# A change to a kernel

A Trainium2 kernel in Tile for eight cores. Each change is traced through the code before it is run; then its result is given, and at the end why.

## The inputs

From the reference program:

~~~python
kernel_name = 'mk_metaformer_d1_conv_nchw2048_r4_c02cf1'
_drawn_inputs = setup_float32
def setup_float32(seed: int=0):
    np.random.seed(seed)
    _w = jnp.asarray
    def _rec_inputs():
        import jax
        import jax.numpy as jnp
        _gk = jax.random.key(0)
        x = -0.0002221 + 1 * jax.random.normal(jax.random.fold_in(_gk, 1), (16, 512, 24, 8), jnp.float32)
        return x
    x = _rec_inputs()
    def _L0_conv_setup():
        import jax, jax.numpy as jnp
        from jax import lax
        import numpy as np
        B, C, H, W = (16, 512, 24, 8)
        CR = C // 8
        key = jax.random.key(0)
        k1, k2, k3, k4 = jax.random.split(key, 4)
        x = jax.random.normal(k1, (B, C, H, W), dtype=jnp.float32)
        fc1_w = jax.random.normal(k2, (CR, C), dtype=jnp.float32) * (1.0 / np.sqrt(C))
        fc2_w = jax.random.normal(k3, (C, CR), dtype=jnp.float32) * (1.0 / np.sqrt(CR))
        sa_w = jax.random.normal(k4, (1, 2, 7, 7), dtype=jnp.float32) * 0.1
        return {'x': x, 'fc1_w': fc1_w, 'fc2_w': fc2_w, 'sa_w': sa_w}
    _L0_conv_all = _L0_conv_setup()
    _L0_conv_in = {k: v for k, v in _L0_conv_all.items() if k in ('fc1_w', 'fc2_w', 'sa_w')}
    del _L0_conv_all
    def _L0_ffn_setup():
        import jax, jax.numpy as jnp
        import numpy as np
        EPS = 1e-05
        def _bitlinear(x, w):
            rms = jax.lax.rsqrt(jnp.maximum(jnp.mean(w * w), EPS))
            w_quant = jnp.clip(jnp.round(w * rms), -1.0, 1.0) / rms
            w_quant = jax.lax.stop_gradient(w_quant - w) + w
            scale = 127.0 / jnp.maximum(jnp.max(jnp.abs(x), axis=-1, keepdims=True), EPS)
            x_quant = jnp.clip(jnp.round(x * scale), -128.0, 127.0) / scale
            x_quant = jax.lax.stop_gradient(x_quant - x) + x
            return jnp.einsum('bsd,fd->bsf', x_quant, w_quant)
        key = jax.random.key(0)
        k1, k2, k3 = jax.random.split(key, 3)
        n_embd, d_ff = (512, 2048)
        B, S = (4, 512)
        x = jax.random.normal(k1, (B, S, n_embd), dtype=jnp.float32)
        w1 = jax.random.normal(k2, (d_ff, n_embd), dtype=jnp.float32) * 0.02
        w2 = jax.random.normal(k3, (n_embd, d_ff), dtype=jnp.float32) * 0.02
        return {'x': x, 'w1': w1, 'w2': w2}
    _L0_ffn_all = _L0_ffn_setup()
    _L0_ffn_in = {k: v for k, v in _L0_ffn_all.items() if k in ('w1', 'w2')}
    del _L0_ffn_all
    return {'x': x, 'L0_conv_fc1_w': _L0_conv_in['fc1_w'], 'L0_conv_fc2_w': _L0_conv_in['fc2_w'], 'L0_conv_sa_w': _L0_conv_in['sa_w'], 'L0_ffn_w1': _L0_ffn_in['w1'], 'L0_ffn_w2': _L0_ffn_in['w2']}
def setup_float32(seed=0):
    import zlib
    import numpy as np
    out = dict(_drawn_inputs(seed))
    spreads = {}
    factors = {}
    for name, (base, spread) in spreads.items():
        noise = np.random.default_rng([zlib.crc32(name.encode()), seed]).standard_normal(out[name].shape)
        drawn = base * np.exp(spread * noise) if base else spread * noise
        out[name] = jnp.asarray(drawn.astype(out[name].dtype))
    for name, factor in factors.items():
        out[name] = (out[name] * factor).astype(out[name].dtype)
    return out
def setup_inputs():
    return {k: jnp.asarray(v).astype(jnp.bfloat16) for k, v in setup_float32(0).items()}
~~~

## The kernel

This version passes the check below. Lines that stand in the diff are not repeated here, as marked.

~~~python
import concourse.bass as bass
from concourse import mybir
from concourse.libnrt import (
    PhysicalAddress,
    get_dma_mask_from_physical,
    logical_to_physical_core_id,
)
from concourse.masks import make_identity
F32 = mybir.dt.float32
BF = mybir.dt.bfloat16
FP16 = mybir.dt.float16
ALU = mybir.AluOpType
ACT = mybir.ActivationFunctionType
AX = mybir.AxisListType
MAGIC = 1536.0
MESH = ("core_a", "core_b", "hbm")
PIECES = {0: [(0, 0, 128), (1, 0, 64)], 1: [(1, 64, 128), (2, 0, 128)]}
def input_shard_spec():
    return {
        "x": (MESH, None, None, None),
        "L0_ffn_w1": (MESH, None),
        "L0_ffn_w2": (None, MESH),
    }
def kernel(tc, ins, outs):
    nc = tc.nc
    x, fc1, fc2, saw = ins["x"], ins["L0_conv_fc1_w"], ins["L0_conv_fc2_w"], ins["L0_conv_sa_w"]
# ... lines 27 to 32 stand in the diff
        tc.psum_pool(name="ps", bufs=1) as pp,
    ):
        def psA(shape, dt, name):
# ... lines 36 to 51 stand in the diff
        w2r = sb([128, 4, 256], BF, "w2r")
# ... lines 53 to 83 stand in the diff
                        base=-95, pattern=[[1, 96]], channel_multiplier=1)
        sel = sb([128, 3, 2], BF, "sel")
        V.memset(sel[:], 0.0)
        V.memset(sel[:, 0, 0:1], 1.0)
# ... lines 88 to 169 stand in the diff
        fc1T = sb([128, 4, 64], BF, "fc1T")
        S.copy(fc1T[:], pt[:])
        pt = psT([64, 4, 128], BF, "fc2p")
        for j in range(4):
# ... lines 174 to 390 stand in the diff
~~~

## The check

Each version is built for the chip and then run in the instruction-level simulator with its race detector on. The run must end, and the outputs must be finite and agree with the reference within bounds. A version can fail by a data race, a semaphore race, a deadlock, NaN or inf, wrong values, a read of memory that it has not written, or a refusal by the build. The simulator fills memory that was never written with NaN and refuses most reads of bytes that still belong to an earlier tile. Tile gives a tile its slot at its first write; tiles of one tag take their slots in the order in which the code first writes them, while other ready work may be reordered; a deadlock over slots is found when the kernel is built.

## Change 1, to the kernel above

~~~diff
--- before.py
+++ after.py
@@ -27,6 +27,7 @@
     w1, w2 = ins["L0_ffn_w1"], ins["L0_ffn_w2"]
     out = outs[0]
     V, S, T, G, SY = nc.vector, nc.scalar, nc.tensor, nc.gpsimd, nc.sync
+    ET = mybir.EngineType
     with (
         tc.sbuf_pool(name="const", bufs=1) as cp,
         tc.tile_pool(name="dram", bufs=1, space=bass.MemoryType.DRAM) as dp,
@@ -36,16 +37,14 @@
             return pp.tile(shape, dt, tag="A", bufs=4, name=name)
         def psT(shape, dt, name):
             return pp.tile(shape, dt, tag="T", bufs=2, name=name)
-        def psB(shape, dt, name):
-            return pp.tile(shape, dt, tag="B", bufs=1, name=name)
         def psM(shape, dt, name):
-            return pp.tile(shape, dt, tag="M", bufs=1, name=name)
+            return pp.tile(shape, dt, tag="M", bufs=2, name=name)
         def sb(shape, dt, name):
             return cp.tile(shape, dt, name=name, tag=name, bufs=1)
-        sumall = sb([1, 8, 2], F32, "sumall")
+        sumall = [sb([1, 8, 2], F32, f"sumall{k}") for k in range(2)]
         w1all = sb([128, 8, 4, 256], BF, "w1all")
         w2all = sb([128, 8, 2, 512], BF, "w2all")
-        gath = [sb([128, 8, 768], BF, "gath0"), sb([128, 8, 384], BF, "gath1a"), sb([128, 8, 384], BF, "gath1b")]
+        gath = [sb([128, 8, 384], BF, f"gath{k}") for k in range(4)]
         xs = sb([128, 2, 4, 192], BF, "xs")
         xv = x.rearrange("b (p j) h w -> p b j (h w)", j=4)
         w1r = sb([128, 2, 512], BF, "w1r")
@@ -53,31 +52,34 @@
         fc1r = sb([64, 512], BF, "fc1r")
         fc2r = sb([128, 4, 64], BF, "fc2r")
         pad = sb([94, 15], BF, "pad")
-        V.memset(pad[:], 0.0)
+        SY.dma_start(out=xs[:, 0], in_=xv[:, 0])
         S.dma_start(out=w1r[:], in_=w1.rearrange("(i p) c -> p i c", i=2))
-        SY.dma_start(out=w2r[:], in_=w2.rearrange("(p j) f -> p j f", j=4))
-        S.dma_start(out=xs[:, 0], in_=xv[:, 0])
         SY.dma_start(out=xs[:, 1], in_=xv[:, 1])
-        for ch in range(2):
-            G.dma_start(out=pad[ch * 47 + 20:ch * 47 + 27, 4:11], in_=saw[0, ch])
-        S.dma_start(out=fc1r[:], in_=fc1[:, :])
+        S.dma_start(out=w2r[:], in_=w2.rearrange("(p j) f -> p j f", j=4))
+        SY.dma_start(out=fc1r[:], in_=fc1[:, :])
         SY.dma_start(out=fc2r[:], in_=fc2.rearrange("(p j) r -> p j r", j=4))
         cc_cm = tc.collective(
             replica_groups=[list(range(8))],
-            shared_outs=[sumall[:], w1all[:], w2all[:], *[g[:] for g in gath]], sems=6)
+            shared_outs=[*[t[:] for t in sumall], w1all[:], w2all[:], *[g[:] for g in gath]], sems=8)
         cc = cc_cm.__enter__()
+        ms_cm = tc.manual_schedule(engines={ET.PE, ET.DVE, ET.Activation, ET.Pool})
+        ms_cm.__enter__()
+        V.memset(pad[:], 0.0)
+        warm = sb([128, 1], F32, "warm")
+        V.memset(warm[:], 0.0)
+        S.activation(warm[:], warm[:], ACT.Gelu)
+        idb = sb([128, 128], BF, "idb")
+        make_identity(nc, idb[:])
+        for ch in range(2):
+            G.dma_start(out=pad[ch * 47 + 20:ch * 47 + 27, 4:11], in_=saw[0, ch])
         ones = sb([128, 128], F32, "ones")
         V.memset(ones[:], 1.0)
         nhalf = sb([128, 1], F32, "nhalf")
         V.memset(nhalf[:], -0.5)
-        phalf = sb([128, 2], F32, "phalf")
+        phalf = sb([128, 1], F32, "phalf")
         V.memset(phalf[:], 0.5)
-        idf = sb([128, 128], F32, "idf")
-        make_identity(nc, idf[:])
-        idb = sb([128, 128], BF, "idb")
-        V.tensor_copy(idb[:], idf[:])
         idh = sb([128, 128], FP16, "idh")
-        V.tensor_copy(idh[:], idf[:])
+        make_identity(nc, idh[:])
         rev = sb([96, 96], BF, "rev")
         G.memset(rev[:], 0.0)
         G.affine_select(out=rev[:], in_=rev[:], compare_op=ALU.not_equal, fill=1.0,
@@ -88,82 +90,303 @@
         V.memset(sel[0:64, 1, 0:1], 1.0)
         V.memset(sel[64:128, 1, 1:2], 1.0)
         V.memset(sel[:, 2, 1:2], 1.0)
+        NP = 47 * 15
+        pd = dp.tile([94, 15], BF, name="pd")
+        SY.dma_start(out=pd[:], in_=pad[:])
+        traw = []
+        for hf in range(2):
+            t = sb([96, 2, 360], BF, f"thalf{hf}")
+            for ch in range(2):
+                src = pd[0:1, 0:1]
+                src = bass.AP(tensor=src.tensor, offset=src.offset + ch * NP + hf * 12 * 15,
+                              ap=[[15, 12], [1, 8], [1, 353]])
+                SY.dma_start(out=t[:, ch, 0:353], in_=src)
+            traw.append(t)
+        xt = [sb([128, 512], BF, f"xt{c}") for c in range(3)]
+        xn = [sb([128, 512], BF, f"xn{c}") for c in range(3)]
+        px, stt, mv, rs1 = {}, {}, {}, {}
+        pT = [pp.tile([128, 2, 384], BF, tag="A", bufs=4, name=f"xnT{h}") for h in range(2)]
+        def x_transposes(c, psl, v):
+            if c not in px:
+                px[c] = psT([128, 512], BF, "xp")
+            for j in range(4):
+                T.transpose(px[c][psl, j * 128:(j + 1) * 128], v[:, j, :], idb[:])
+        def ln1_stats(c):
+            st = sb([128, 6], F32, f"st{c}")
+            V.bn_stats(st[:], px[c][:])
+            S.copy(xt[c][:], px[c][:])
+            m = mv[c] = sb([128, 2], F32, f"mv{c}")
+            V.bn_aggr(m[:], st[:])
+            V.tensor_scalar(out=m[:, 1:2], in0=m[:, 1:2], scalar1=1e-6, scalar2=None, op0=ALU.add)
+            rs1[c] = sb([128, 1], F32, f"rs{c}")
+            G.tensor_tensor(out=rs1[c][:], in0=m[:, 1:2], in1=nhalf[:], op=ALU.pow)
+        def ln1_apply(c):
+            V.tensor_scalar(out=xn[c][:], in0=xt[c][:], scalar1=mv[c][:, 0:1], scalar2=rs1[c][:],
+                            op0=ALU.subtract, op1=ALU.mult)
+        def ln1_transposes(c):
+            for j in range(4):
+                T.transpose(pT[j // 2][:, j % 2, c * 128:(c + 1) * 128], xn[c][:, j * 128:(j + 1) * 128], idb[:])
         ssum = sb([128, 2], F32, "ssum")
-        sq = sb([128, 1024], BF, "sq")
-        S.activation(sq[:], w1r[:].rearrange("p i c -> p (i c)"), ACT.Square, accum_out=ssum[:, 0:1])
-        sq2 = sb([128, 1024], BF, "sq2")
-        w2f = w2r[:].rearrange("p i c -> p (i c)")
-        V.scalar_tensor_tensor(out=sq2[:], in0=w2f, scalar=1.0, in1=w2f, op0=ALU.mult, op1=ALU.mult,
-                               accum_out=ssum[:, 1:2])
-        pm = psM([1, 2], F32, "pm_sum")
-        T.matmul(pm[:], lhsT=ones[:, 0:1], rhs=ssum[:], start=True, stop=True)
-        mysum = sb([1, 2], F32, "mysum")
-        V.tensor_copy(mysum[:], pm[:])
-        inc = cc.remote_dma_broadcast_einops(sumall[:], mysum[:], remote_sem=cc.sems[0], repeat="R p f -> S p R f")
-        cc.wait_inc(cc.sems[0], inc, acquire=[sumall[:]])
-        def tok_views(c):
+        mysum = sb([1, 2, 2], F32, "mysum")
+        def gram(blocks, k):
+            pm = psM([128, 128], F32, "pm_gram")
+            for n, blk in enumerate(blocks):
+                T.matmul(pm[:], lhsT=blk, rhs=blk, start=(n == 0), stop=(n == len(blocks) - 1))
+            junk = sb([128, 128], F32, f"gjunk{k}")
+            V.tensor_tensor_reduce(out=junk[:], in0=pm[:], in1=idb[:], scale=1.0, scalar=0.0,
+                                   op0=ALU.mult, op1=ALU.add, accum_out=ssum[:, k:k + 1])
+        def send_sum(k):
+            pm = psM([1, 2], F32, "pm_sum")
+            for n in range(2):
+                T.matmul(pm[:, n:n + 1], lhsT=ones[:, 0:1], rhs=ssum[:, k:k + 1], start=True, stop=True)
+            V.tensor_copy(mysum[:, k, :], pm[:])
+            inc = cc.remote_dma_broadcast_einops(sumall[k][:], mysum[:, k, :], remote_sem=cc.sems[k],
+                                                 repeat="R p f -> S p R f")
+            cc.wait_inc(cc.sems[k], inc, acquire=[sumall[k][:]])
+        th = [sb([128, 1], F32, f"th{k}") for k in range(2)]
+        def threshold(k):
+            pm = psM([128, 16], F32, "pm_bc")
+            T.matmul(pm[:], lhsT=ones[0:1, :], rhs=sumall[k][:].rearrange("o r k -> o (r k)"), start=True, stop=True)
+            gg = sb([128, 1], F32, f"gg{k}")
+            V.tensor_reduce(gg[:], pm[:], axis=AX.X, op=ALU.add)
+            V.tensor_scalar(out=gg[:], in0=gg[:], scalar1=0.125 / (2048 * 512), scalar2=0.25e-5, op0=ALU.mult, op1=ALU.max)
+            G.tensor_tensor(out=th[k][:], in0=gg[:], in1=phalf[:], op=ALU.pow)
+        def ternary(k, wt, allt):
+            sh = list(wt.shape)
+            pos = sb(sh, BF, f"wpos{k}")
+            neg = sb(sh, BF, f"wneg{k}")
+            q = sb(sh, BF, f"wq{k}")
+            V.tensor_scalar(out=pos[:], in0=wt[:], scalar1=th[k][:], scalar2=None, op0=ALU.is_gt)
+            V.tensor_scalar(out=neg[:], in0=wt[:], scalar1=-1.0, scalar2=th[k][:], op0=ALU.mult, op1=ALU.is_gt)
+            V.tensor_tensor(out=q[:], in0=pos[:], in1=neg[:], op=ALU.subtract)
+            fl = allt[:].rearrange("p r a b -> p r (a b)")
+            inc = cc.remote_dma_broadcast_einops(fl, q[:].rearrange("p a b -> p (a b)"),
+                                                 remote_sem=cc.sems[2 + k], repeat="R p f -> S p R f")
+            cc.wait_inc(cc.sems[2 + k], inc, acquire=[allt[:]])
+        thalf = []
+        def conv_compact():
+            for hf in range(2):
+                tcmp = sb([96, 2, 24, 8], BF, f"tcmp{hf}")
+                S.copy(tcmp[:], traw[hf][:].rearrange("p c (h w) -> p c h w", w=15)[:, :, :, 0:8])
+                thalf.append(tcmp[:].rearrange("p c h w -> p c (h w)"))
+        tz = {}
+        TZ = {"A": (0, 0, 0, 128, 0), "B": (0, 0, 128, 64, 0), "C": (1, 64, 0, 64, 64), "D": (1, 0, 64, 128, 64)}
+        for name in "ABCD":
+            tz[name] = sb([128, 2, 256], BF, f"tz{name}")
+            V.memset(tz[name][:, :, 192 * (1 - TZ[name][0]):192 * (1 - TZ[name][0]) + 64], 0.0)
+        def toeplitz(name):
+            b, prow, t0, nt, c0 = TZ[name]
+            pt = psT([128, 2, 192], BF, "tzp")
+            for ch in range(2):
+                for hf in range(2):
+                    T.matmul(
+                        pt[prow:prow + nt, ch, 96 * (1 - hf):96 * (1 - hf) + 96],
+                        lhsT=thalf[hf][:, ch, t0:t0 + nt], rhs=rev[:], is_transpose=True)
+            S.copy(tz[name][prow:prow + nt, :, c0:c0 + 192], pt[prow:prow + nt, :, :])
+        x1 = [sb([128, 512], BF, f"x1_{c}") for c in range(3)]
+        xsum = [sb([128, 1], F32, f"xsum{c}") for c in range(3)]
+        yy = [sb([128, 512], BF, f"yy_{c}") for c in range(3)]
+        xnT = sb([128, 4, 384], BF, "xnT")
+        pool = [sb([128, 4, 2], BF, f"pool{b}") for b in range(2)]
+        hs = [sb([64, 1], BF, f"hs{b}") for b in range(2)]
+        tca = [sb([128, 512], BF, f"tca{b}") for b in range(2)]
+        cak2 = [sb([128, 4], BF, f"cak2{b}") for b in range(2)]
+        ssb = [sb([128, 2, 2], BF, f"ssb{b}") for b in range(2)]
+        tg = [sb([128, 2], F32, f"tg{b}") for b in range(2)]
+        pca = {}
+        def at_avg(b):
+            bs = slice(b * 192, (b + 1) * 192)
+            pv = psM([128, 4], F32, "pm_avg")
+            cs = [c for c, _, _ in PIECES[b]]
+            for j in range(4):
+                for n, c in enumerate(cs):
+                    T.matmul(pv[:, j:j + 1], lhsT=xn[c][:, j * 128:(j + 1) * 128], rhs=sel[:, c, b:b + 1],
+                             start=(n == 0), stop=(n == len(cs) - 1))
+            S.mul(pool[b][:, :, 0], pv[:], 1.0 / 192.0)
+            for h in range(2):
+                S.copy(xnT[:, 2 * h:2 * h + 2, bs], pT[h][:, :, bs])
+        def at_max(b):
+            bs = slice(b * 192, (b + 1) * 192)
+            for h in range(2):
+                V.tensor_reduce(pool[b][:, 2 * h:2 * h + 2, 1], pT[h][:, :, bs], axis=AX.X, op=ALU.max)
+        def at_fc(b):
+            ph = psM([64, 2], F32, "pm_h")
+            for j in range(4):
+                T.matmul(ph[:], lhsT=fc1T[:, j, :], rhs=pool[b][:, j, :], start=(j == 0), stop=(j == 3))
+            hr = sb([64, 2], F32, f"hr{b}")
+            V.tensor_scalar(out=hr[:], in0=ph[:], scalar1=0.0, scalar2=0.0, op0=ALU.max, op1=ALU.add, accum_out=hs[b][:])
+            pc = pca[b] = psA([128, 512], F32, "pca")
+            T.matmul(pc[:], lhsT=hs[b][:].to_broadcast([64, 128]), rhs=fc2T[:], start=True, stop=True)
+            pk = psM([128, 4], F32, "pm_col")
+            for j in range(4):
+                T.matmul(pk[:, j:j + 1], lhsT=fc2T[:, j * 128:(j + 1) * 128], rhs=hs[b][:], start=True, stop=True)
+            S.activation(tca[b][:], pc[:], ACT.Tanh, scale=0.5)
+            cak = sb([128, 4], F32, f"cak{b}")
+            S.activation(cak[:], pk[:], ACT.Tanh, scale=0.5)
+            return cak
+        def at_gain(b, cak):
+            V.tensor_scalar(out=tca[b][:], in0=tca[b][:], scalar1=1.0, scalar2=None, op0=ALU.add)
+            V.tensor_scalar(out=cak2[b][:], in0=cak[:], scalar1=0.5 / 512, scalar2=0.5 / 512, op0=ALU.mult, op1=ALU.add)
+        def at_mean(b):
+            psv = psM([128, 2], F32, "pm_sv")
+            if b == 0:
+                cols = [(0, 0, 128), (1, 128, 192)]
+            else:
+                cols = [(0, 128, 256), (1, 256, 384)]
+            for n, k0, k1_ in cols:
+                for j in range(4):
+                    T.matmul(psv[0:k1_ - k0, n:n + 1], lhsT=xnT[:, j, k0:k1_], rhs=cak2[b][:, j:j + 1], start=(j == 0), stop=(j == 3))
+            for n, k0, k1_ in cols:
+                S.copy(ssb[b][0:k1_ - k0, 0, n:n + 1], psv[0:k1_ - k0, n:n + 1])
+        def at_y(b):
+            for n, (c, p0, p1) in enumerate(PIECES[b]):
+                V.tensor_tensor_reduce(out=yy[c][p0:p1, :], in0=tca[b][p0:p1, :], in1=xn[c][p0:p1, :], scale=0.5,
+                                       scalar=-3.0e38, op0=ALU.mult, op1=ALU.max,
+                                       accum_out=ssb[b][p0:p1, 1, n:n + 1])
+        def at_conv(b):
+            pg = psM([128, 2], F32, "pm_g")
+            for n in range(2):
+                k = 0
+                for ch in range(2):
+                    for pn, (tn, (c, p0, p1)) in enumerate(zip("AB" if b == 0 else "CD", PIECES[b])):
+                        T.matmul(pg[:, n:n + 1], lhsT=tz[tn][p0:p1, ch, n * 128:(n + 1) * 128],
+                                 rhs=ssb[b][p0:p1, ch, pn:pn + 1], start=(k == 0), stop=(k == 3))
+                        k += 1
+            S.activation(tg[b][:], pg[:], ACT.Tanh, scale=0.5)
+        def at_gate(b):
+            V.tensor_scalar(out=tg[b][:], in0=tg[b][:], scalar1=0.5, scalar2=0.5, op0=ALU.mult, op1=ALU.add)
+        def at_out(b, n):
+            c, p0, p1 = PIECES[b][n]
+            V.scalar_tensor_tensor(out=x1[c][p0:p1, :], in0=yy[c][p0:p1, :], scalar=tg[b][p0:p1, n:n + 1],
+                                   in1=xt[c][p0:p1, :], op0=ALU.mult, op1=ALU.add, accum_out=xsum[c][p0:p1, :])
+        w1v = w1all[:].rearrange("p r j f -> p j r f")
+        q1T = [sb([128, 4, 128], BF, f"q1T{c}") for c in range(3)]
+        q2T = [sb([128, 16, 128], BF, f"q2T{c}") for c in range(3)]
+        k1 = [sb([128, 1], F32, f"k1{c}") for c in range(3)]
+        hm = [sb([128, 8], F32, f"hm{c}") for c in range(3)]
+        hh = [sb([128, 2048], BF, f"h{c}") for c in range(3)]
+        hx = [sb([128, 2, 512], BF, f"hx{c}") for c in range(3)]
+        def norm2(c):
+            xc = sb([128, 512], BF, f"xc{c}")
+            V.tensor_scalar(out=xc[:], in0=x1[c][:], scalar1=512.0, scalar2=xsum[c][:], op0=ALU.mult, op1=ALU.subtract)
+            sqc = sb([128, 512], BF, f"sqc{c}")
+            vs = sb([128, 2], F32, f"vs{c}")
+            S.activation(sqc[:], xc[:], ACT.Square, scale=1.0 / 512.0, accum_out=vs[:, 0:1])
+            am = sb([128, 4], F32, f"am{c}")
+            V.tensor_reduce(am[:, 0:1], xc[:], axis=AX.X, op=ALU.max, apply_absolute_value=True)
+            V.tensor_scalar(out=am[:, 1:2], in0=am[:, 0:1], scalar1=512.0 * 1e-5 * (1e-5 ** 0.5), scalar2=1.0 / 127.0,
+                            op0=ALU.max, op1=ALU.mult)
+            V.reciprocal(am[:, 2:3], am[:, 1:2])
+            q1 = sb([128, 512], FP16, f"q1{c}")
+            V.tensor_scalar(out=q1[:], in0=xc[:], scalar1=am[:, 2:3], scalar2=MAGIC, op0=ALU.mult, op1=ALU.add)
+            V.tensor_scalar(out=vs[:, 1:2], in0=vs[:, 0:1], scalar1=1.0 / 512.0, scalar2=1e-5, op0=ALU.mult, op1=ALU.add)
+            rs = sb([128, 1], F32, f"rs2{c}")
+            G.tensor_tensor(out=rs[:], in0=vs[:, 1:2], in1=nhalf[:], op=ALU.pow)
+            return q1, am, rs
+        def q1_transposes(c, q1):
+            pq = psT([128, 4, 128], FP16, "q1p")
+            for j in range(4):
+                T.transpose(pq[:, j, :], q1[:, j * 128:(j + 1) * 128], idh[:])
+            S.activation(q1T[c][:], pq[:], ACT.Copy, bias=-MAGIC)
+        def k1_scale(c, am, rs):
+            V.tensor_scalar(out=am[:, 3:4], in0=am[:, 1:2], scalar1=rs[:], scalar2=2.0 / 512.0, op0=ALU.mult, op1=ALU.mult)
+            V.tensor_scalar(out=k1[c][:], in0=am[:, 3:4], scalar1=th[0][:], scalar2=None, op0=ALU.mult)
+        def mm1_group(c, n):
+            pa = psA([128, 512], F32, "pa")
+            for j in range(4):
+                T.matmul(pa[:], lhsT=q1T[c][:, j, :], rhs=w1v[:, j, 2 * n:2 * n + 2, :], start=(j == 0), stop=(j == 3))
+            S.activation(hh[c][:, n * 512:(n + 1) * 512], pa[:], ACT.Gelu, scale=k1[c][:])
+        def hmax(c, n):
+            h, t = hh[c], hx[c]
+            if n == 1:
+                G.tensor_tensor(out=t[:, 0, :], in0=h[:, 0:512], in1=h[:, 512:1024], op=ALU.abs_max)
+            elif n == 2:
+                G.tensor_tensor(out=t[:, 1, :], in0=t[:, 0, :], in1=h[:, 1024:1536], op=ALU.abs_max)
+            elif n == 3:
+                V.tensor_reduce(hm[c][:, 0:1], t[:, 1, :], axis=AX.X, op=ALU.max, apply_absolute_value=True)
+                V.tensor_reduce(hm[c][:, 1:2], h[:, 1536:2048], axis=AX.X, op=ALU.max, apply_absolute_value=True)
+                V.tensor_tensor(out=hm[c][:, 4:5], in0=hm[c][:, 0:1], in1=hm[c][:, 1:2], op=ALU.max)
+        q2 = [sb([128, 2048], FP16, f"q2{c}") for c in range(3)]
+        def quant2(c):
+            m = hm[c]
+            V.tensor_scalar(out=m[:, 5:6], in0=m[:, 4:5], scalar1=1e-5, scalar2=1.0 / 127.0, op0=ALU.max, op1=ALU.mult)
+            V.reciprocal(m[:, 6:7], m[:, 5:6])
+            for hf in range(2):
+                hs_ = slice(hf * 1024, (hf + 1) * 1024)
+                V.tensor_scalar(out=q2[c][:, hs_], in0=hh[c][:, hs_], scalar1=m[:, 6:7], scalar2=MAGIC, op0=ALU.mult, op1=ALU.add)
+            V.tensor_scalar(out=m[:, 7:8], in0=m[:, 5:6], scalar1=th[1][:], scalar2=2.0, op0=ALU.mult, op1=ALU.mult)
+        def q2_transposes(c, hf, eng):
+            pq = psT([128, 8, 128], FP16, "q2p")
+            for k in range(8):
+                T.transpose(pq[:, k, :], q2[c][:, (hf * 8 + k) * 128:(hf * 8 + k + 1) * 128], idh[:])
+            dst = q2T[c][:, hf * 8:hf * 8 + 8, :]
+            if eng is S:
+                S.activation(dst, pq[:], ACT.Copy, bias=-MAGIC)
+            else:
+                V.tensor_scalar(out=dst, in0=pq[:], scalar1=-MAGIC, scalar2=None, op0=ALU.add)
+        oT = {(b, hf): sb([128, 2, 192], BF, f"oT{b}{hf}") for b in range(2) for hf in range(2)}
+        oo = [sb([128, 512], BF, f"o{c}") for c in range(3)]
+        ov = out.rearrange("(r b) (p j) h w -> b p r (j h w)", b=2, j=4)
+        def send(b, hf):
+            k = 2 * b + hf
+            sem = cc.sems[4 + k]
+            src = oT[b, hf][:].rearrange("p j t -> p (j t)")
+            dst = ov[b][:, :, hf * 384:(hf + 1) * 384]
+            for arm in tc.SwitchCoreId([ET.Pool, ET.SP], n=256):
+                node = arm.node_id_4
+                rank = arm.logical % 8
+                home = arm.logical - rank
+                phys = [logical_to_physical_core_id(home + r, node, trn_type="TRN2") for r in range(8)]
+                masks = [get_dma_mask_from_physical(p, phys[0]) for p in phys]
+                if rank == 0:
+                    cc.wait_entry_barrier(synchronizes=[gath[k][:]])
+                    total = sum(bin(m).count("1") for m in masks[1:])
+                    SY.dma_start(out=dst[:, 0, :], in_=src)
+                    cc.wait_inc(sem, total, acquire=[gath[k][:]])
+                    SY.dma_start(out=dst[:, 1:8, :], in_=gath[k][:, 1:8, :])
+                else:
+                    pa = PhysicalAddress.from_phys(phys[0], node_id=node)
+                    cc.remote_dma(gath[k][:, rank, :], src, remote_sem=sem, pid=pa.pnc, routing_id=pa.rid,
+                                  dma_engine_mask=masks[rank])
+        def mm2_half(c, hf):
+            cs_ = slice(hf * 256, (hf + 1) * 256)
+            po = psA([128, 256], F32, "po")
+            for k in range(16):
+                T.matmul(po[:], lhsT=q2T[c][:, k, :], rhs=w2all[:, k // 2, k % 2, cs_], start=(k == 0), stop=(k == 15))
+            V.scalar_tensor_tensor(out=oo[c][:, cs_], in0=po[:], scalar=hm[c][:, 7:8], in1=x1[c][:, cs_], op0=ALU.mult, op1=ALU.add)
+        def out_half(c, hf):
+            pq = psT([128, 2, 128], BF, "op")
+            for j in range(2):
+                jj = 2 * hf + j
+                T.transpose(pq[:, j, :], oo[c][:, jj * 128:(jj + 1) * 128], idb[:])
             if c == 0:
-                return [(slice(0, 128), xs[:, 0, :, 0:128])]
-            if c == 2:
-                return [(slice(0, 128), xs[:, 1, :, 64:192])]
-            return [(slice(0, 64), xs[:, 0, :, 128:192]), (slice(64, 128), xs[:, 1, :, 0:64])]
-        xt, xn = [], []
-        pT = [pp.tile([128, 2, 384], BF, tag="A", bufs=4, name=f"xnT{h}") for h in range(2)]
-        for c in range(3):
-            px = psT([128, 512], BF, "xp")
-            for j in range(4):
-                for psl, v in tok_views(c):
-                    T.transpose(px[psl, j * 128:(j + 1) * 128], v[:, j, :], idb[:])
-            st = sb([128, 6], F32, f"st{c}")
-            V.bn_stats(st[:], px[:])
-            xtc = sb([128, 512], BF, f"xt{c}")
-            S.copy(xtc[:], px[:])
-            mv = sb([128, 2], F32, f"mv{c}")
-            V.bn_aggr(mv[:], st[:])
-            V.tensor_scalar(out=mv[:, 1:2], in0=mv[:, 1:2], scalar1=1e-6, scalar2=None, op0=ALU.add)
-            rs = sb([128, 1], F32, f"rs{c}")
-            G.tensor_tensor(out=rs[:], in0=mv[:, 1:2], in1=nhalf[:], op=ALU.pow)
-            xnc = sb([128, 512], BF, f"xn{c}")
-            V.tensor_scalar(out=xnc[:], in0=xtc[:], scalar1=mv[:, 0:1], scalar2=rs[:], op0=ALU.subtract, op1=ALU.mult)
-            for j in range(4):
-                T.transpose(pT[j // 2][:, j % 2, c * 128:(c + 1) * 128], xnc[:, j * 128:(j + 1) * 128], idb[:])
-            xt.append(xtc)
-            xn.append(xnc)
+                S.copy(oT[0, hf][:, :, 0:128], pq[:])
+            elif c == 1:
+                S.copy(oT[0, hf][:, :, 128:192], pq[:, :, 0:64])
+                S.copy(oT[1, hf][:, :, 0:64], pq[:, :, 64:128])
+            else:
+                S.copy(oT[1, hf][:, :, 64:192], pq[:])
+        x_transposes(0, slice(0, 128), xs[:, 0, :, 0:128])
+        x_transposes(1, slice(0, 64), xs[:, 0, :, 128:192])
+        ln1_stats(0)
+        gram([w1r[:, i, j * 128:(j + 1) * 128] for i in range(2) for j in range(4)], 0)
+        x_transposes(1, slice(64, 128), xs[:, 1, :, 0:64])
+        ln1_apply(0)
+        ln1_stats(1)
+        send_sum(0)
         w1t = sb([128, 4, 256], BF, "w1t")
         pt = psT([128, 4, 256], BF, "w1p")
         for j in range(4):
             for i in range(2):
                 T.transpose(pt[:, j, i * 128:(i + 1) * 128], w1r[:, i, j:512:4], idb[:])
         S.copy(w1t[:], pt[:])
-        w2t = sb([128, 2, 512], BF, "w2t")
-        pt = psT([128, 2, 512], BF, "w2p")
-        for j in range(4):
-            for i in range(2):
-                T.transpose(pt[:, i, j * 128:(j + 1) * 128], w2r[:, j, i * 128:(i + 1) * 128], idb[:])
-        S.copy(w2t[:], pt[:])
-        pm = psM([128, 16], F32, "pm_bc")
-        T.matmul(pm[:], lhsT=ones[0:1, :], rhs=sumall[:].rearrange("o r k -> o (r k)"), start=True, stop=True)
-        gg = sb([128, 2], F32, "gg")
-        V.tensor_reduce(gg[:], pm[:].rearrange("p (r k) -> p k r", k=2), axis=AX.X, op=ALU.add)
-        V.tensor_scalar(out=gg[:], in0=gg[:], scalar1=1.0 / (2048 * 512), scalar2=1e-5, op0=ALU.mult, op1=ALU.max)
-        gs = sb([128, 2], F32, "gs")
-        G.tensor_tensor(out=gs[:], in0=gg[:], in1=phalf[:], op=ALU.pow)
-        th = sb([128, 2, 2], F32, "th")
-        V.tensor_scalar(out=th[:, 0, :], in0=gs[:], scalar1=0.5, scalar2=None, op0=ALU.mult)
-        V.tensor_scalar(out=th[:, 1, :], in0=gs[:], scalar1=-0.5, scalar2=None, op0=ALU.mult)
-        def ternary(k, wt, allt):
-            sh = list(wt.shape)
-            pos = sb(sh, BF, f"wpos{k}")
-            neg = sb(sh, BF, f"wneg{k}")
-            q = sb(sh, BF, f"wq{k}")
-            V.tensor_scalar(out=pos[:], in0=wt[:], scalar1=th[:, 0, k:k + 1], scalar2=None, op0=ALU.is_gt)
-            V.tensor_scalar(out=neg[:], in0=wt[:], scalar1=th[:, 1, k:k + 1], scalar2=None, op0=ALU.is_lt)
-            V.tensor_tensor(out=q[:], in0=pos[:], in1=neg[:], op=ALU.subtract)
-            fl = allt[:].rearrange("p r a b -> p r (a b)")
-            inc = cc.remote_dma_broadcast_einops(fl, q[:].rearrange("p a b -> p (a b)"),
-                                                 remote_sem=cc.sems[1 + k], repeat="R p f -> S p R f")
-            cc.wait_inc(cc.sems[1 + k], inc, acquire=[allt[:]])
-        ternary(0, w1t, w1all)
+        ln1_transposes(0)
+        ln1_apply(1)
+        ln1_transposes(1)
+        x_transposes(2, slice(0, 128), xs[:, 1, :, 64:192])
+        at_avg(0)
+        at_max(0)
+        threshold(0)
         pt = psT([128, 4, 64], BF, "fc1p")
         for j in range(4):
             T.transpose(pt[:, j, :], fc1r[:, j:512:4], idb[0:64, 0:64])
@@ -174,217 +397,97 @@
             T.transpose(pt[:, j, :], fc2r[:, j, :], idb[:])
         fc2T = sb([64, 512], BF, "fc2T")
         S.copy(fc2T[:], pt[:].rearrange("p j c -> p (j c)"))
-        NP = 47 * 15
-        pd = dp.tile([94, 15], BF, name="pd")
-        G.dma_start(out=pd[:], in_=pad[:])
-        thalf = []
-        for hf in range(2):
-            t = sb([96, 2, 360], BF, f"thalf{hf}")
-            for ch in range(2):
-                src = pd[0:1, 0:1]
-                src = bass.AP(tensor=src.tensor, offset=src.offset + ch * NP + hf * 12 * 15,
-                              ap=[[15, 12], [1, 8], [1, 353]])
-                SY.dma_start(out=t[:, ch, 0:353], in_=src)
-            tcmp = sb([96, 2, 24, 8], BF, f"tcmp{hf}")
-            G.tensor_copy(tcmp[:], t[:].rearrange("p c (h w) -> p c h w", w=15)[:, :, :, 0:8])
-            thalf.append(tcmp[:].rearrange("p c h w -> p c (h w)"))
-        tz = {}
-        for name, b, prow, t0, nt, c0 in (("A", 0, 0, 0, 128, 0), ("B", 0, 0, 128, 64, 0),
-                                          ("C", 1, 64, 0, 64, 64), ("D", 1, 0, 64, 128, 64)):
-            tt = sb([128, 2, 256], BF, f"tz{name}")
-            V.memset(tt[:, :, 192 * (1 - b):192 * (1 - b) + 64], 0.0)
-            pt = psT([128, 2, 192], BF, "tzp")
-            for ch in range(2):
-                for hf in range(2):
-                    T.matmul(
-                        pt[prow:prow + nt, ch, 96 * (1 - hf):96 * (1 - hf) + 96],
-                        lhsT=thalf[hf][:, ch, t0:t0 + nt], rhs=rev[:], is_transpose=True)
-            S.copy(tt[prow:prow + nt, :, c0:c0 + 192], pt[prow:prow + nt, :, :])
-            tz[name] = tt
-        x1 = [sb([128, 512], BF, f"x1_{c}") for c in range(3)]
-        xsum = [sb([128, 1], F32, f"xsum{c}") for c in range(3)]
-        yy = [sb([128, 512], BF, f"yy_{c}") for c in range(3)]
-        xnT = sb([128, 4, 384], BF, "xnT")
-        def attention(b):
-            bs = slice(b * 192, (b + 1) * 192)
-            pool = sb([128, 4, 2], BF, f"pool{b}")
-            pv = psM([128, 4], F32, "pm_avg")
-            cs = [c for c, _, _ in PIECES[b]]
-            for j in range(4):
-                for n, c in enumerate(cs):
-                    T.matmul(pv[:, j:j + 1], lhsT=xn[c][:, j * 128:(j + 1) * 128], rhs=sel[:, c, b:b + 1],
-                             start=(n == 0), stop=(n == len(cs) - 1))
-            S.mul(pool[:, :, 0], pv[:], 1.0 / 192.0)
-            for h in range(2):
-                V.tensor_reduce(pool[:, 2 * h:2 * h + 2, 1], pT[h][:, :, bs], axis=AX.X, op=ALU.max)
-            for h in range(2):
-                S.copy(xnT[:, 2 * h:2 * h + 2, bs], pT[h][:, :, bs])
-            ph = psM([64, 2], F32, "pm_h")
-            for j in range(4):
-                T.matmul(ph[:], lhsT=fc1T[:, j, :], rhs=pool[:, j, :], start=(j == 0), stop=(j == 3))
-            hr = sb([64, 2], F32, f"hr{b}")
-            V.tensor_scalar(out=hr[:], in0=ph[:], scalar1=0.0, scalar2=None, op0=ALU.max)
-            hb = sb([64, 128], BF, f"hb{b}")
-            V.tensor_scalar(out=hb[:], in0=ones[0:64, :], scalar1=hr[:, 0:1], scalar2=hr[:, 1:2], op0=ALU.mult, op1=ALU.add)
-            pc = psA([128, 512], F32, "pca")
-            T.matmul(pc[:], lhsT=hb[:], rhs=fc2T[:], start=True, stop=True)
-            tca = sb([128, 512], BF, f"tca{b}")
-            S.activation(tca[:], pc[:], ACT.Tanh, scale=0.5)
-            V.tensor_scalar(out=tca[:], in0=tca[:], scalar1=1.0, scalar2=None, op0=ALU.add)
-            pk = psM([128, 4], F32, "pm_col")
-            for j in range(4):
-                T.matmul(pk[:, j:j + 1], lhsT=fc2T[:, j * 128:(j + 1) * 128], rhs=hb[:, 0:1], start=True, stop=True)
-            cak = sb([128, 4], BF, f"cak{b}")
-            S.activation(cak[:], pk[:], ACT.Tanh, scale=0.5)
-            cak2 = sb([128, 4], BF, f"cak2{b}")
-            V.tensor_scalar(out=cak2[:], in0=cak[:], scalar1=0.5, scalar2=0.5, op0=ALU.mult, op1=ALU.add)
-            psv = psM([128, 2], F32, "pm_sv")
-            ssb = sb([128, 2, 2], BF, f"ssb{b}")
-            if b == 0:
-                cols = [(0, 0, 128), (1, 128, 192)]
-            else:
-                cols = [(0, 128, 256), (1, 256, 384)]
-            for n, k0, k1_ in cols:
-                for j in range(4):
-                    T.matmul(psv[0:k1_ - k0, n:n + 1], lhsT=xnT[:, j, k0:k1_], rhs=cak2[:, j:j + 1], start=(j == 0), stop=(j == 3))
-            for n, k0, k1_ in cols:
-                S.mul(ssb[0:k1_ - k0, 0, n:n + 1], psv[0:k1_ - k0, n:n + 1], 1.0 / 512.0)
-            for n, (c, p0, p1) in enumerate(PIECES[b]):
-                V.tensor_tensor_reduce(out=yy[c][p0:p1, :], in0=tca[p0:p1, :], in1=xn[c][p0:p1, :], scale=0.5,
-                                       scalar=-3.0e38, op0=ALU.mult, op1=ALU.max,
-                                       accum_out=ssb[p0:p1, 1, n:n + 1])
-            pg = psM([128, 2], F32, "pm_g")
-            for n in range(2):
-                k = 0
-                for pn, (tn, (c, p0, p1)) in enumerate(zip("AB" if b == 0 else "CD", PIECES[b])):
-                    for ch in range(2):
-                        T.matmul(pg[:, n:n + 1], lhsT=tz[tn][p0:p1, ch, n * 128:(n + 1) * 128],
-                                 rhs=ssb[p0:p1, ch, pn:pn + 1], start=(k == 0), stop=(k == 3))
-                        k += 1
-            tg = sb([128, 2], F32, f"tg{b}")
-            S.activation(tg[:], pg[:], ACT.Tanh, scale=0.5)
-            V.tensor_scalar(out=tg[:], in0=tg[:], scalar1=0.5, scalar2=0.5, op0=ALU.mult, op1=ALU.add)
-            for n, (c, p0, p1) in enumerate(PIECES[b]):
-                V.scalar_tensor_tensor(out=x1[c][p0:p1, :], in0=yy[c][p0:p1, :], scalar=tg[p0:p1, n:n + 1],
-                                       in1=xt[c][p0:p1, :], op0=ALU.mult, op1=ALU.add, accum_out=xsum[c][p0:p1, :])
-        w1v = w1all[:].rearrange("p r j f -> p j r f")
-        oT = [sb([128, 4, 192], BF, f"oT{b}") for b in range(2)]
-        q1T, q2T, hm = [None] * 3, [None] * 3, [None] * 3
-        def norm2(c):
-            mn = sb([128, 1], F32, f"mn{c}")
-            V.tensor_scalar(out=mn[:], in0=xsum[c][:], scalar1=1.0 / 512.0, scalar2=None, op0=ALU.mult)
-            xc = sb([128, 512], BF, f"xc{c}")
-            V.tensor_scalar(out=xc[:], in0=x1[c][:], scalar1=mn[:], scalar2=None, op0=ALU.subtract)
-            sqc = sb([128, 512], BF, f"sqc{c}")
-            vs = sb([128, 2], F32, f"vs{c}")
-            S.activation(sqc[:], xc[:], ACT.Square, accum_out=vs[:, 0:1])
-            am = sb([128, 4], F32, f"am{c}")
-            V.tensor_reduce(am[:, 0:1], xc[:], axis=AX.X, op=ALU.max, apply_absolute_value=True)
-            V.tensor_scalar(out=vs[:, 1:2], in0=vs[:, 0:1], scalar1=1.0 / 512.0, scalar2=1e-5, op0=ALU.mult, op1=ALU.add)
-            rs = sb([128, 1], F32, f"rs2{c}")
-            G.tensor_tensor(out=rs[:], in0=vs[:, 1:2], in1=nhalf[:], op=ALU.pow)
-            V.tensor_scalar(out=am[:, 1:2], in0=am[:, 0:1], scalar1=rs[:], scalar2=1e-5, op0=ALU.mult, op1=ALU.max)
-            V.reciprocal(am[:, 2:3], am[:, 1:2])
-            V.tensor_scalar(out=am[:, 3:4], in0=am[:, 2:3], scalar1=rs[:], scalar2=127.0, op0=ALU.mult, op1=ALU.mult)
-            q1 = sb([128, 512], FP16, f"q1{c}")
-            V.tensor_scalar(out=q1[:], in0=xc[:], scalar1=am[:, 3:4], scalar2=MAGIC, op0=ALU.mult, op1=ALU.add)
-            k1 = sb([128, 1], F32, f"k1{c}")
-            V.tensor_scalar(out=k1[:], in0=am[:, 1:2], scalar1=gs[:, 0:1], scalar2=1.0 / 127.0, op0=ALU.mult, op1=ALU.mult)
-            pq = psT([128, 4, 128], FP16, "q1p")
-            for j in range(4):
-                T.transpose(pq[:, j, :], q1[:, j * 128:(j + 1) * 128], idh[:])
-            t = sb([128, 4, 128], BF, f"q1T{c}")
-            S.activation(t[:], pq[:], ACT.Copy, bias=-MAGIC)
-            q1T[c] = (t, k1)
-        def mm1(c):
-            t, k1 = q1T[c]
-            h = sb([128, 2048], BF, f"h{c}")
-            hm[c] = sb([128, 8], F32, f"hm{c}")
-            m = hm[c]
-            for n in range(4):
-                pa = psA([128, 512], F32, "pa")
-                for j in range(4):
-                    T.matmul(pa[:], lhsT=t[:, j, :], rhs=w1v[:, j, 2 * n:2 * n + 2, :], start=(j == 0), stop=(j == 3))
-                S.activation(h[:, n * 512:(n + 1) * 512], pa[:], ACT.Gelu, scale=k1[:])
-                V.tensor_reduce(m[:, n:n + 1], h[:, n * 512:(n + 1) * 512], axis=AX.X, op=ALU.max, apply_absolute_value=True)
-            V.tensor_reduce(m[:, 4:5], m[:, 0:4], axis=AX.X, op=ALU.max)
-            V.tensor_scalar(out=m[:, 5:6], in0=m[:, 4:5], scalar1=1e-5, scalar2=1.0 / 127.0, op0=ALU.max, op1=ALU.mult)
-            V.reciprocal(m[:, 6:7], m[:, 5:6])
-            V.tensor_scalar(out=m[:, 7:8], in0=m[:, 5:6], scalar1=gs[:, 1:2], scalar2=None, op0=ALU.mult)
-            q2 = sb([128, 2048], FP16, f"q2{c}")
-            for hf in range(2):
-                hs = slice(hf * 1024, (hf + 1) * 1024)
-                V.tensor_scalar(out=q2[:, hs], in0=h[:, hs], scalar1=m[:, 6:7], scalar2=MAGIC, op0=ALU.mult, op1=ALU.add)
-            t2 = sb([128, 16, 128], BF, f"q2T{c}")
-            for hf in range(2):
-                pq = psT([128, 8, 128], FP16, "q2p")
-                for k in range(8):
-                    T.transpose(pq[:, k, :], q2[:, (hf * 8 + k) * 128:(hf * 8 + k + 1) * 128], idh[:])
-                if hf == 0:
-                    S.activation(t2[:, 0:8, :], pq[:], ACT.Copy, bias=-MAGIC)
-                else:
-                    V.tensor_scalar(out=t2[:, 8:16, :], in0=pq[:], scalar1=-MAGIC, scalar2=None, op0=ALU.add)
-            q2T[c] = t2
-        def send(k, src, sem):
-            ov = out.rearrange("(r b) (p j) h w -> b p r (j h w)", b=2, j=4)
-            if k == 0:
-                dst = ov[0]
-            else:
-                dst = ov[1][:, :, (k - 1) * 384:k * 384]
-            for arm in tc.SwitchCoreId([mybir.EngineType.Pool, mybir.EngineType.SP], n=256):
-                node = arm.node_id_4
-                rank = arm.logical % 8
-                home = arm.logical - rank
-                phys = [logical_to_physical_core_id(home + r, node, trn_type="TRN2") for r in range(8)]
-                masks = [get_dma_mask_from_physical(p, phys[0]) for p in phys]
-                if rank == 0:
-                    cc.wait_entry_barrier(synchronizes=[gath[k][:]])
-                    total = sum(bin(m).count("1") for m in masks[1:])
-                    cc.wait_inc(sem, total, acquire=[gath[k][:]])
-                    SY.dma_start(out=dst[:, 0, :], in_=src)
-                    SY.dma_start(out=dst[:, 1:8, :], in_=gath[k][:, 1:8, :])
-                else:
-                    pa = PhysicalAddress.from_phys(phys[0], node_id=node)
-                    cc.remote_dma(gath[k][:, rank, :], src, remote_sem=sem, pid=pa.pnc, routing_id=pa.rid,
-                                  dma_engine_mask=masks[rank])
-        def mm2(c):
-            o = sb([128, 512], BF, f"o{c}")
-            for hf in range(2):
-                cs_ = slice(hf * 256, (hf + 1) * 256)
-                if c < 2:
-                    if hf:
-                        continue
-                    cs_ = slice(0, 512)
-                w = cs_.stop - cs_.start
-                po = (psB if hf == 0 else psM)([128, w], F32, "po")
-                for k in range(16):
-                    T.matmul(po[:], lhsT=q2T[c][:, k, :], rhs=w2all[:, k // 2, k % 2, cs_], start=(k == 0), stop=(k == 15))
-                V.scalar_tensor_tensor(out=o[:, cs_], in0=po[:], scalar=hm[c][:, 7:8], in1=x1[c][:, cs_], op0=ALU.mult, op1=ALU.add)
-                nj = w // 128
-                j0 = cs_.start // 128
-                pq = psT([128, nj, 128], BF, "op")
-                for j in range(nj):
-                    T.transpose(pq[:, j, :], o[:, (j0 + j) * 128:(j0 + j + 1) * 128], idb[:])
-                js = slice(j0, j0 + nj)
-                if c == 0:
-                    S.copy(oT[0][:, :, 0:128], pq[:])
-                elif c == 1:
-                    S.copy(oT[0][:, :, 128:192], pq[:, :, 0:64])
-                    S.copy(oT[1][:, :, 0:64], pq[:, :, 64:128])
-                    send(0, oT[0][:].rearrange("p j t -> p (j t)"), cc.sems[3])
-                else:
-                    S.copy(oT[1][:, js, 64:192], pq[:])
-                    send(1 + hf, oT[1][:, js, :].rearrange("p j t -> p (j t)"), cc.sems[4 + hf])
-        attention(0)
-        norm2(0)
+        cak = at_fc(0)
+        ln1_stats(2)
+        ternary(0, w1t, w1all)
+        conv_compact()
+        toeplitz("A")
+        toeplitz("B")
+        at_gain(0, cak)
+        at_mean(0)
+        at_y(0)
+        ln1_apply(2)
+        ln1_transposes(2)
+        at_conv(0)
+        at_avg(1)
+        at_max(1)
+        at_gate(0)
+        at_out(0, 0)
+        n2 = norm2(0)
+        cak = at_fc(1)
+        q1_transposes(0, n2[0])
+        at_out(0, 1)
+        at_gain(1, cak)
+        at_mean(1)
+        k1_scale(0, n2[1], n2[2])
+        at_y(1)
+        mm1_group(0, 0)
+        gram([w2r[:, j, i * 128:(i + 1) * 128] for i in range(2) for j in range(4)], 1)
+        send_sum(1)
+        toeplitz("C")
+        toeplitz("D")
+        mm1_group(0, 1)
+        at_conv(1)
+        hmax(0, 1)
+        at_gate(1)
+        at_out(1, 0)
+        n2 = norm2(1)
+        mm1_group(0, 2)
+        threshold(1)
+        w2t = sb([128, 2, 512], BF, "w2t")
+        pt = psT([128, 2, 512], BF, "w2p")
+        for j in range(4):
+            for i in range(2):
+                T.transpose(pt[:, i, j * 128:(j + 1) * 128], w2r[:, j, i * 128:(i + 1) * 128], idb[:])
+        S.copy(w2t[:], pt[:])
+        q1_transposes(1, n2[0])
+        k1_scale(1, n2[1], n2[2])
+        mm1_group(0, 3)
+        at_out(1, 1)
+        hmax(0, 2)
         ternary(1, w2t, w2all)
-        mm1(0)
-        attention(1)
-        norm2(1)
-        mm1(1)
-        mm2(0)
-        norm2(2)
-        mm1(2)
-        mm2(1)
-        mm2(2)
+        hmax(0, 3)
+        quant2(0)
+        mm1_group(1, 0)
+        n2 = norm2(2)
+        mm1_group(1, 1)
+        hmax(1, 1)
+        q2_transposes(0, 0, S)
+        q1_transposes(2, n2[0])
+        k1_scale(2, n2[1], n2[2])
+        mm1_group(1, 2)
+        hmax(1, 2)
+        q2_transposes(0, 1, V)
+        mm1_group(1, 3)
+        hmax(1, 3)
+        quant2(1)
+        mm1_group(2, 0)
+        mm1_group(2, 1)
+        hmax(2, 1)
+        q2_transposes(1, 0, S)
+        mm1_group(2, 2)
+        hmax(2, 2)
+        q2_transposes(1, 1, V)
+        mm1_group(2, 3)
+        hmax(2, 3)
+        quant2(2)
+        mm2_half(0, 0)
+        q2_transposes(2, 0, S)
+        out_half(0, 0)
+        mm2_half(1, 0)
+        q2_transposes(2, 1, S)
+        out_half(1, 0)
+        send(0, 0)
+        mm2_half(0, 1)
+        out_half(0, 1)
+        mm2_half(1, 1)
+        mm2_half(2, 0)
+        out_half(1, 1)
+        send(0, 1)
+        mm2_half(2, 1)
+        out_half(2, 0)
+        send(1, 0)
+        out_half(2, 1)
+        send(1, 1)
+        ms_cm.__exit__(None, None, None)
         cc_cm.__exit__(None, None, None)
~~~

### Trace

1. Hunks in order.
- An engine alias `ET` is added. Tag "B" goes, and "M" rises to 2 bufs.
- `sumall` becomes two [1,8,2] tiles and `gath` four [128,8,384] tiles.
- Input DMAs move between SP and ACT queues, and the `pad` memset moves later.
- `sems` goes from 6 to 8. A `manual_schedule` on PE, DVE, Activation and Pool wraps the body.
- Identities are built directly in BF and FP16, and `phalf` shrinks to [128,1].
- The body is cut into functions, and a hand-written call order replaces the old loops.
- The sum of squares becomes a Gram matmul, `th` is per weight, `norm2` works on 512 times the centred value, the h maximum uses Pool, and the output goes in four sends.

2. PSUM banks. "A" 4, "T" 2 and "M" 2 make 8. The largest tiles are `w1p` [128,4,256] BF = 2048 B, `q2p` 8*128*2 = 2048 B and `pa` 512*4 = 2048 B; `pT` is 1536 B. Each fits one bank, and eight banks exist.

3. Slots of "T" under fixed order: can an allocation wait for a reader that stands later? First writes run px0, px1, w1p, px2, fc1p, fc2p. w1p needs px0 free; `ln1_stats(0)` stands before it. px2 needs a slot; px1 is read by `ln1_stats(1)`, also earlier. px2 then stays live until `ln1_stats(2)`, which stands after `at_fc(0)`. fc1p takes w1p's slot, and fc2p needs the slot of fc1p, freed by `S.copy(fc1T[:], pt[:])`, which is earlier. A strict ring would instead send fc2p to px2's slot and stall. The removed code settles this: its `pT` pair held two "A" slots across four `pa` of `mm1(0)` until `attention(1)`, which a ring of four could not serve. Slots therefore come from a free pool, and no cycle forms.

4. "A": pT0, pT1, pca0, pca1. `mm1_group(0, 0)` stands after `at_max(1)` and `at_avg(1)`, the last readers of `pT`, and after both Tanh reads. Later `pa` and `po` tiles are each read directly after their matmuls. "M": each of pm_gram, pm_sum, pm_avg, pm_bc, pm_h, pm_col, pm_sv and pm_g has its reader in the same function. Code order is a topological order, so in-order engines can follow it.

5. Gram sum. `w1r` is [128,2,512], giving 8 blocks of 128 columns; `w2r` is [128,4,256], also 8. The diagonal of the accumulated product is the sum of squares per column, `in1=idb[:]` keeps that diagonal, and the add accumulates it in fp32. `send_sum` writes two equal columns. Its second `start=True` clears bits and not data, as the Trainium skill's PSUM page states, so column 0 survives. `threshold` adds 16 values, twice the total; times 0.125/N this is 0.25*mean, floored at 0.25e-5, and the root is half the scale. The old threshold was 0.5*gs, which agrees. `neg` computes -w > th, the old w < -th.

6. norm2 scaling. `xc` = 512*x1 - xsum, and Square carries 1/512, so the variance is unchanged. am1 = max|xc|/127, and q1 = xc/am1 + 1536 stays within 1409..1663, integers exact in FP16. `k1` = am1*rs*(2/512)*th0 equals the old am*rs*gs/127. The floor differs only for vanishing rows. `m[:, 7:8]` = m5*th1*2 likewise equals m5*gs1.

7. Attention. `hs` is the sum of the two relu columns, cast to BF like the old `hb`. `hs[b][:].to_broadcast([64, 128])` as the stationary operand repeats that column, so pc has the old value. `cak2` takes the 1/512 that `S.mul` had applied. Is a BF `accum_out` with add accepted by the builder? The passing code has BF `accum_out` only with max; its add accumulations are F32. The Trainium skill does not say what the builder does here. The sum has two terms, so values are safe; refusal stays an open risk.

8. Ordering of values. `at_avg(0)` needs xn0 and xn1: `ln1_apply(1)` precedes it, after px1's second half was transposed. `at_mean(1)` reads xnT 128..383; 128..191 came from `at_avg(0)`, the rest from `at_avg(1)`. `norm2(1)` follows `at_out(0, 1)` (rows 0..63) and `at_out(1, 0)` (rows 64..127). `norm2(2)` follows `at_out(1, 1)`. `at_conv(0)` follows `at_mean(0)` and `at_y(0)`, and the tz pieces A and B. `at_conv(1)` follows C and D. `quant2(0)` follows `threshold(1)`. `mm1_group(0, 0)` follows `k1_scale(0, ...)`, and w1all is acquired in `ternary(0, ...)`.

9. Unwritten bytes. `thalf` tiles hold 353 of 360 columns; the compaction's highest index is 23*15+7 = 352, so it stays inside. The DRAM read ends at 705+180+165+7+352 = 1409, the last element of 94*15. Each tz tile gets 64 zeroed columns beside 192 copied, on the rows that `at_conv` reads.

10. h maximum. `hmax(c,1)` combines pieces 0 and 1, `hmax(c,2)` adds piece 2, and `hmax(c,3)` reduces that with piece 3; the largest magnitude survives whatever sign abs_max leaves. Both Pool operands are in SBUF. Whether Pool accepts `abs_max` on BF the Trainium skill does not say; `pow` on Pool already stands in the passing code.

11. Sends. Semaphores are 0,1 for sums, 2,3 for weights and 4..7 for outputs, all distinct within `sems=8`. `oT[b, hf]` flattens to 384, matching `gath[k][:, rank, :]` and the `dst` slice hf*384. send(0,0) follows out_half(0,0) and (1,0); send(0,1) follows (0,1) and (1,1); send(1,0) follows (1,0) and (2,0); send(1,1) follows (1,1) and (2,1). Rank 0's own store moves before the wait and writes row 0 only, disjoint from rows 1:8. The entry barrier aside, ranks 1 to 7 wait for nothing from rank 0 there, and no Pool arithmetic remains after the first send.

12. Could Pool waits in the broadcasts cross between cores? Every core issues send_sum(0), ternary(0), send_sum(1), ternary(1) in one order, and each send depends only on earlier local work, so no core waits on a later one.

13. SBUF. `gath` stays at 24576 B. The sum of large tiles is near 170 KiB per partition, far below 208 KiB.

14. Weighing. No fault on the printed lines. The riskiest new access is fc2p's slot while px2 is live, closed by `S.copy(fc1T[:], pt[:])` and the free pool. The remaining doubt is a refusal of BF `accum_out=hs[b][:]` or of Pool `abs_max`. The forecast is a pass.

Verdict before the run: it passes the check (chance of passing: 74 in 100).

### Result

The version was refused by the build.

~~~text
AssertionError: tensor_tensor on nc.gpsimd: abs_max with in0 dt.bfloat16, in1 dt.bfloat16 and out dt.bfloat16 has no Pool-engine datapath: with a floating-point out the Pool engine runs only pow, or add, subtract and mult on floating-point inputs (neuron-cc: NCC_IBIR766 "the Pool engine only supports pow/add/subtract/mult for float TensorTensor", or NCC_IXCG966 / NCC_IXCG083 when in0 is a 32- or 64-bit integer); use nc.vector.tensor_tensor
~~~

## Trying a fix

Step 10 left this open and step 14 ranked it as a doubt. The two `G.tensor_tensor` lines in `hmax` run `abs_max` with bfloat16 operands, outside Pool's pow, add, subtract and mult. The repair keeps the three-step maximum but needs VectorE. The other printed Pool `tensor_tensor` calls use `pow`.

~~~diff
--- before.py
+++ after.py
@@ -300,7 +300,7 @@
             h, t = hh[c], hx[c]
             if n == 1:
-                G.tensor_tensor(out=t[:, 0, :], in0=h[:, 0:512], in1=h[:, 512:1024], op=ALU.abs_max)
+                V.tensor_tensor(out=t[:, 0, :], in0=h[:, 0:512], in1=h[:, 512:1024], op=ALU.abs_max)
             elif n == 2:
-                G.tensor_tensor(out=t[:, 1, :], in0=t[:, 0, :], in1=h[:, 1024:1536], op=ALU.abs_max)
+                V.tensor_tensor(out=t[:, 1, :], in0=t[:, 0, :], in1=h[:, 1024:1536], op=ALU.abs_max)
             elif n == 3:
                 V.tensor_reduce(hm[c][:, 0:1], t[:, 1, :], axis=AX.X, op=ALU.max, apply_absolute_value=True)
~~~

The message itself names `nc.vector.tensor_tensor`, and the operands and tiles stay the same, so space totals do not move. Each call stands after the Gelu that writes its piece and before the reduction of `t[:, 1, :]`, so the fixed VectorE order gains no cycle. The build had already passed `at_fc(0)` and `at_fc(1)` with their BF `accum_out`. What remains is a fault in the sends or slots that the refusal hid. Chance of passing: 76 in 100.

The patched version stopped with an error in the simulator.

~~~text
concourse.bass_interp.WorkerFailure: Worker process crashed during simulation: 1 (exit code 1), 2 (exit code 1), 3 (exit code 1), 4 (exit code 1), 5 (exit code 1), 6 (exit code 1), 7 (exit code 1), 8 (exit code 1)
Worker 1 raised NotImplementedError: DVE TensorTensor wait:S[Activation_88]>=32 out=[dt.bfloat16@hx0_225_set:[[1024, 128], [1, 512]]] in=[dt.bfloat16@h0_222_set:[[2048, 128], [1, 512]], dt.bfloat16@h0_222_set+512:[[2048, 128], [1, 512]]] op=AluOpType.abs_max  update:S[DVE_88]++1 layer=timed_kernel: abs_max has no VectorE implementation on trn2 (neuron-cc rejects it); use GpSimd
(The other workers' errors are in this exception's `raised`, and on stderr.)
~~~

### A second try, on top of the first

The build refusal is gone, but the first patch fell short: the simulator reports that `abs_max` has no VectorE implementation on trn2. The named instruction reads `h0_222_set` at offsets 0 and 512, 512 bfloat16 columns each, and writes `hx0_225_set`. That is `hmax(0, 1)`; `hmax(c, 2)` has the same slip. Pool refuses this op on these dtypes, so no engine can take the two-input form. The message's advice to use GpSimd cannot serve bfloat16. The repair has to give the largest magnitude of 2048 columns by an operation that exists. `V.tensor_reduce` with `apply_absolute_value=True` stood in the passing kernel and stands in `norm2`, which ran earlier. Three partial maxima, over columns 0:1024, 1024:1536 and 1536:2048, keep the staged calls, and a last reduction joins them in column 4. `hx` then has no use.

~~~diff
--- before.py
+++ after.py
@@ -266,5 +266,4 @@
         hm = [sb([128, 8], F32, f"hm{c}") for c in range(3)]
         hh = [sb([128, 2048], BF, f"h{c}") for c in range(3)]
-        hx = [sb([128, 2, 512], BF, f"hx{c}") for c in range(3)]
         def norm2(c):
             xc = sb([128, 512], BF, f"xc{c}")
@@ -298,13 +297,12 @@
             S.activation(hh[c][:, n * 512:(n + 1) * 512], pa[:], ACT.Gelu, scale=k1[c][:])
         def hmax(c, n):
-            h, t = hh[c], hx[c]
+            h = hh[c]
             if n == 1:
-                V.tensor_tensor(out=t[:, 0, :], in0=h[:, 0:512], in1=h[:, 512:1024], op=ALU.abs_max)
+                V.tensor_reduce(hm[c][:, 0:1], h[:, 0:1024], axis=AX.X, op=ALU.max, apply_absolute_value=True)
             elif n == 2:
-                V.tensor_tensor(out=t[:, 1, :], in0=t[:, 0, :], in1=h[:, 1024:1536], op=ALU.abs_max)
+                V.tensor_reduce(hm[c][:, 1:2], h[:, 1024:1536], axis=AX.X, op=ALU.max, apply_absolute_value=True)
             elif n == 3:
-                V.tensor_reduce(hm[c][:, 0:1], t[:, 1, :], axis=AX.X, op=ALU.max, apply_absolute_value=True)
-                V.tensor_reduce(hm[c][:, 1:2], h[:, 1536:2048], axis=AX.X, op=ALU.max, apply_absolute_value=True)
-                V.tensor_tensor(out=hm[c][:, 4:5], in0=hm[c][:, 0:1], in1=hm[c][:, 1:2], op=ALU.max)
+                V.tensor_reduce(hm[c][:, 2:3], h[:, 1536:2048], axis=AX.X, op=ALU.max, apply_absolute_value=True)
+                V.tensor_reduce(hm[c][:, 4:5], hm[c][:, 0:3], axis=AX.X, op=ALU.max)
         q2 = [sb([128, 2048], FP16, f"q2{c}") for c in range(3)]
         def quant2(c):
~~~

`hmax(c, 1)` follows `mm1_group(c, 0)` and `mm1_group(c, 1)`, so every column it reads has been written, and the later stages likewise follow their pieces. `quant2` reads column 4, written once from columns 0 to 2. The SBUF total falls by the three `hx` tiles. All eight cores had already reached `hmax(0, 1)` in VectorE order, past attention and the first `norm2`. A race or wrong value in the second product or the four sends remains possible. Chance of passing: 80 in 100.

The patched version passed the check.

The pass confirms that the absolute maximum by `V.tensor_reduce` removes both refusals; it was not run on a chip. The patch cures the fault for the check and gives up the share of the `h` maximum on Pool. "All eight cores had already reached `hmax(0, 1)`" is not shown: the message prints that instruction for worker 1 alone. Its "past attention" is false too: `at_gate(1)`, `at_out(1, 0)` and `at_out(1, 1)` stand after `hmax(0, 1)` in the VectorE order. The first forecast left open only the sends or slots, yet the replacement operator itself failed.

## Why change 1 failed

By the build's message, Pool's `tensor_tensor` with a floating-point output takes only `pow`, or `add`, `subtract` and `mult` on floating-point inputs. By the simulator's message, VectorE's `tensor_tensor` has no `abs_max` on trn2 either. Before the change, `mm1` avoided both limits: it took the magnitude inside `V.tensor_reduce` with `apply_absolute_value=True`, one input at a time.

On a chip. The build refuses this version, so no program exists and nothing reaches a chip.

The trace in hindsight. Step 10 went wrong. It checked that both operands are in SBUF and that the magnitude survives, then left legality open: "`pow` on Pool already stands in the passing code". That shows only that `pow` is accepted. In the printed starting kernel every `G.tensor_tensor` uses `ALU.pow`, and every maximum of `h` is a `V.tensor_reduce`; nothing printed spoke for `abs_max` in a `tensor_tensor` on either engine. Step 14's "No fault on the printed lines" is therefore false; the step kept the operator as a remaining doubt beside a forecast of a pass and ranked the slot of fc2p as the riskiest access.

The other doubt, in step 7, the bfloat16 `accum_out=hs[b][:]`, was no fault: that line stands unchanged in the patched version, which passed.

Step 3 reached a sound end by a weak proof. The starting kernel prints no `manual_schedule`, so the reads of `pT` in `attention(1)`, which need nothing from `mm1(0)`, could run ahead of it, and a ring of four is not excluded by that code. The patched version keeps the same order of "T" tiles.

Step 12's "each send depends only on earlier local work" is false. The broadcast in `ternary` sends `q`, which depends on `th[k]`, and `threshold(k)` reads `sumall[k]`, which the peers write. `cc.wait_inc` as called here adds no Pool wait of its own: it declares the count, and later accesses of the buffer in `acquire=` wait for it. The entry barrier aside, no cycle follows, because every core issues these broadcasts in the same order, `send_sum(0)` needs only local data, and each later send stands behind waits for earlier sends alone.

To carry over. When a change moves an elementwise operation to another engine, check the operator together with the engine and the dtypes. By the messages, for a floating-point output Pool's `tensor_tensor` takes only `pow`, `add`, `subtract` and `mult`, and VectorE's has no `abs_max` on trn2; a largest magnitude can come from `V.tensor_reduce` with `apply_absolute_value=True`.
